# Causal attention with position slopes, then an eight-expert feed-forward layer

A Trainium2 kernel in raw Bass, and a series of changes to it. Each change is traced through the code, then its result is given.

Every engine runs its own instruction stream, and semaphores alone order the streams. For each of eight rows the tensor engine projects transposed halves of the normalised row into PSUM banks 2 to 5 and V tiles into banks 6 and 7, while the scalar and vector engines copy results out and split them into high and low parts. `turn_rows` puts the next row's transposes in banks 0 and 1, and from row `EARLY_FROM` on `max_unit` places the score blocks for row 0's maxima in PSUM as well, which `row_max` reduces into `mx`. Later loops form the attention, choose tokens for each expert by bisection on the router's chances, and run the sorted tiles through the experts.

## The inputs

The reference program's inputs, by name, type and shape:

~~~text
L0_attn_x: float32 [8, 512, 256]
L0_attn_W_kqv: float32 [256, 768]
L0_attn_b_kqv: float32 [768]
L0_attn_W_proj: float32 [256, 256]
L0_attn_b_proj: float32 [256]
L0_attn_slopes: float32 [16]
L0_ffn_Wg: float32 [256, 8]
L0_ffn_W1: float32 [8, 256, 512]
L0_ffn_W2: float32 [8, 512, 256]
~~~

## The kernel

This version passes the check below. Parts that the changes do not touch are left out, as marked.

~~~python
from contextlib import ExitStack
import concourse.bass as bass
from concourse import mybir
F32, F16, BF16 = mybir.dt.float32, mybir.dt.float16, mybir.dt.bfloat16
I32, U32 = mybir.dt.int32, mybir.dt.uint32
ALU = mybir.AluOpType
ACT = mybir.ActivationFunctionType
AX = mybir.AxisListType.X
P = 128
B, S, E, H, D = 8, 512, 256, 16, 16
T = B * S
NT = T // P
TB = S // P
EC = E // P
X, FF = 8, 512
FC = FF // P
CAP = T // X
SLOTS = 8
AHEAD = 4
OUT_BANKS = (4, 5, 0, 1)
HID_BANKS = (2, 3, 6)
HID = len(HID_BANKS)
ROWS_FIRST = 3
TILES = NT + X
WORK = TILES - 1
HG = 4
NG = H // HG
NP = H // 2
WS = 256.0
WQ = 16.0
SCORE = 1.0 / (4.0 * WQ * WQ)
POS = 32.0
SHIFT = 32768.0
NEG = -1e30 / SCORE
FAR_Q = -60000.0
EPS = 1e-5
HALF = 64
R_DATA = 3
BLOCKS = 3
ROWS = BLOCKS * D
R_SHIFT = R_DATA + ROWS
R_FREE = R_SHIFT + 2
QROWS = ROWS + 2
FARS = HALF - R_FREE
FAR = -(-S // (2 * FARS + 1))
MID = 256
VW = D + 1
ROW = 2 * E + 4
BITS = 30
ROUTED = 4
SCATTERS = ((5, 4), (6, 4))
YN = NG + 1
NO_TOKEN = 1 << 20
UNITS = [((0, 3),), ((1, 3),), ((0, 2), (0, 0)), ((1, 2), (1, 0)), ((0, 1), (1, 1))]
NU = len(UNITS)
EARLY_FROM = 5
EARLY = 4 * (B - EARLY_FROM)
EARLY_AT = lambda n, c: 4 * (n - EARLY_FROM) + c
max_bank = lambda u: 6 * (u % 2) if u < EARLY else 2 * (u % 2)
PIECES = [(0, (0,)), (1, (0,)), (0, (1, 3)), (1, (1, 3)), (None, (2,))]
PARTS = [(c, j) for c in range(2) for j in range(len(PIECES))]
NSJ = len(PARTS)
SLOTS_ROW = NSJ * NG
LEAD = 10
STEPS = [(0, u) for u in (1, 8, 15, 22, 29, 36)] + [(n, u) for n in range(1, ROUTED) for u in (2, 8, 14)]
at_slot = lambda n, u: (n + u // SLOTS_ROW, u % SLOTS_ROW // NSJ, u % NSJ)
COUNT_AT = {at_slot(n, u): it for it, (n, u) in enumerate(STEPS)}
TOTAL_AT = {at_slot(n, u + 5): it for it, (n, u) in enumerate(STEPS)}
TAKE_AT = {at_slot(n, u + 6): it for it, (n, u) in enumerate(STEPS)}
assert 2 * len(STEPS) == BITS
UNITS_BY = lambda n, u: min((n * SLOTS_ROW + u + LEAD) // 2, NU * NG * (B - 1))
UNITS_AT = lambda n, u: range(UNITS_BY(n, u) if n + u else 0, UNITS_BY(n, u + 1))
TURN = SLOTS_ROW - LEAD + 1
PROJECT = {(2, 2): (0, (0, 1)), (2, 3): (0, (2, 3)), (2, 5): (1, (0, 1)), (2, 6): (1, (2, 3)),
           (2, 8): (2, (0, 1)), (2, 9): (2, (2, 3)), (3, 3): (3, (0, 1)), (3, 4): (3, (2, 3))}
RESIDUAL = {(2, 4): 0, (2, 7): 1, (3, 0): 2, (3, 5): 3}
W_AT = (0, 512, 1024, 896)
W_ALL = 1280
PIECES_AT = {3: (0,), 6: (1, 2, 3)}
NQ = 4
def layer(nc, x, w_kqv, b_kqv, w_proj, b_proj, slopes, wg, w1, w2, out):
    x_t = x.rearrange("b (t p) e -> b p t e", p=P)
    qk_d = [nc.dram_tensor(f"{n}_parts", [B, 2, r, NP * S], F16, kind="Internal").ap() for n, r in (("k", ROWS), ("q", QROWS))]
    xa_d = nc.dram_tensor("x_plus_attention", [T, E], F32, kind="Internal").ap()
    ws_d = nc.dram_tensor("expert_parts", [X, P, 2, 2, 1024], F16, kind="Internal").ap()
    xs_d = nc.dram_tensor("sorted_rows", [TILES * P, ROW], F16, kind="Internal").ap()
# ... lines 87 to 89 left out
    with ExitStack() as ctx:
        def sb(name, shape, dt):
            return ctx.enter_context(nc.sbuf_tensor(name, shape, dt))
        def sem(name):
            return ctx.enter_context(nc.semaphore(name))
        def sems(name, n=2):
            return [sem(f"{name}{i}") for i in range(n)]
        ps = ctx.enter_context(nc.psum_tensor("ps", [P, 8, 512], F32))
# ... lines 98 to 158 left out
        K_POS, K_ONES = slice(0, 3), slice(32, 34)
        K_FAR, Q_FAR = slice(64, 64 + 2 * FARS), slice(96, 96 + 2 * FARS)
        wk_f = yn[:, :, :].rearrange("p a b -> p (a b)")[:, 0:EC * (3 * E + X)].rearrange("p (k c) -> p k c", k=EC)
        flat = pr_all[:, :, :].rearrange("p a b -> p (a b)")
        at = [0]
        def cut(n_bytes, dt, pattern=None, **dims):
            n = n_bytes // 4
            v = flat[:, at[0]:at[0] + n]
            at[0] += n
            assert at[0] <= 8 * W_ALL
            v = v if dt == F32 else v.bitcast(dt)
            return v.rearrange(pattern, **dims) if pattern else v
# ... lines 171 to 233 left out
        block = ctx.enter_context(nc.Block())
        def after(eng, signal, value):
            if not isinstance(value, int) or value > 0:
                eng.wait_ge(signal, value)
        def wait_apart(eng, signal, value):
            eng.wait_ge(signal, value)
            eng.sem_inc(apart, 1)
        def halves(st, rows):
            return [st[HALF * e + rows.start:HALF * e + rows.stop] for e in range(2)]
        @block.sync
        def _(sp):
# ... lines 245 to 247 left out
            for c in range(4):
                sp.dma_start(bqk[:, c:c + 1], b_kqv[c * P:(c + 1) * P].rearrange("(h d) -> d h", d=D),
                             allow_slow_non_contiguous=True).then_inc(w_in, 16)
            sp.dma_start(sl[0:3, 0, :], slopes.partition_broadcast(3)).then_inc(sl_in, 16)
            sp.wait_ge(const_made, 11)
            for j in range(HG):
# ... lines 254 to 256 left out
            for j in range(HG):
                sp.dma_start(bvs[32 * j:32 * j + D, :, D], b_kqv[2 * E:3 * E].rearrange("(g j d) -> j d g", j=HG, d=D)[j],
                             allow_slow_non_contiguous=True).then_inc(cst_in, 16)
            sp.dma_start(wp[D:D + 1, 0, :], b_proj[None, :]).then_inc(cst_in, 16)
            def constant_rows():
                sp.wait_ge(consts, 1)
                sp.wait_ge(zeros, 4)
                def constants(dst, src):
                    n = dst.shape[0]
                    sp.dma_start(dst, c_rows[src][:, None, :].broadcast_to([n, dst.shape[1], S])).then_inc(rows_in[0], 16)
                for e in range(2):
                    r0 = HALF * e
# ... lines 269 to 274 left out
            def alibi_rows():
                sp.wait_ge(al_made, 2)
                for p in range(2):
                    sp.dma_start(qs[HALF:HALF + 3, p, 1], qs[0:3, 1, 0]).then_inc(rows_in[1], 16)
                sp.wait_ge(rows_in[1], 32)
                sp.dma_start(qs[0:3, 1, 0], qs[0:3, 0, 0]).then_inc(rows_in[2], 16)
            def load_group(n, g):
                p, cs = n % 2, slice(2 * g, 2 * g + 2)
                for e in range(2):
                    for dst, src in ((ks[HALF * e + R_DATA:HALF * e + R_SHIFT, p, cs], qk_d[0]),
                                     (qs[HALF * e + R_DATA:HALF * e + R_FREE, p, e, cs], qk_d[1])):
                        v = src[n, g // 2].rearrange("r (c e n) -> r e c n", e=2, n=S)
                        sp.dma_start(dst, v[:, e, 2 * (g % 2):2 * (g % 2) + 2, :]).then_inc(grp_in[p][g], 16)
            def store_parts(n, c):
                sp.wait_ge(lo_made, 4 * n + c + 1)
                both, again = ((0, 2), (1, 0))[c // 2]
                v = qk_d[c // 2][n, c % 2, :, :]
                sp.dma_start(v[both * D:(both + 2) * D].rearrange("(s d) (h n) -> (d h) s n", s=2, n=S),
                             pt[n % 2][c]).then_inc(parts_out[n % 2][c], 16)
                sp.dma_start(v[again * D:(again + 1) * D].rearrange("d (h n) -> (d h) n", n=S),
                             pt[n % 2][c][:, 0, :]).then_inc(parts_out[n % 2][c], 16)
            def load_x(n):
                sp.dma_start(xr[:, :, :], x_t[n]).then_inc(xr_in, 16)
            for n in range(B):
                if n == 1:
                    sp.wait_ge(const_made, 11)
                    sp.dma_start(qk_d[1][:, :, ROWS:QROWS, :].rearrange("b a r m -> (b a) (r m)"),
                                 empty[0:2 * B, 0:S][:, None, :].broadcast_to([2 * B, 2 * NP, S])).then_inc(zrows_in, 16)
                if n == 3:
                    constant_rows()
# ... lines 305 to 328 left out
            def store_quarter(q):
                x_, a_, j = q // NQ, q % NQ // 2, q % 2
                sp.wait_ge(we_lo, q + 1)
                for part in range(2):
                    sp.dma_start(ws_d[x_, :, part, a_, j * 512:(j + 1) * 512], wq_part[j][part]).then_inc(we_out[j], 16)
            def shift_rows(n):
                sp.wait_ge(c_made, n + 1)
                for e in range(2):
                    for r in range(2):
                        row = HALF * e + R_SHIFT + r
                        sp.dma_start(qs[row:row + 1, n % 2, e].rearrange("p c (t q) -> p (c t) q", q=P),
                                     cc[NP * TB * e:NP * TB * (e + 1), r, :]).then_inc(c_in[n % 2], 16)
            def store_sum(n):
                sp.wait_ge(xadd_made, TB * (n + 1))
                sp.dma_start(xa_t[n], xr[:, :, :]).then_inc(xa_out, 16)
            sp.wait_ge(v_made, NT)
            for q in range(2):
                load_quarter(q)
# ... lines 347 to 350 left out
            for n in range(B):
                for g in range(NG):
# ... lines 353 to 357 left out
                    if n == B - 1 and g == 0:
# ... lines 359 to 361 left out
                        for a_ in range(2):
                            sp.dma_start(w1_sb[:, :, a_, :], ws_d[:, :, a_, 0, :].rearrange("x p w -> p x w")).then_inc(w1_in, 16)
                        sp.wait_ge(s_made, NSJ * NG * (B - 1))
                        sp.dma_start(w2_h, ws_d[:, :, 0, 1, :].rearrange("x p w -> p x w")).then_inc(w2_in, 16)
# ... lines 366 to 375 left out
            def load_rows(s, q):
                sp.dma_start_transpose(out=xT[:, q], in_=xs_d[s * P:(s + 1) * P, 0:2 * E]).then_inc(xT_in[q], 16)
            def load_tokens(s, q):
                sp.dma_start(token[:, q, :], xs_words[s * P:(s + 1) * P, E:E + 2]).then_inc(xs_in[q], 16)
# ... lines 380 to 405 left out
        def _(pool):
            step = [0]
            def mark(ins):
                step[0] += 1
                ins.then_inc(pool_step, 1)
                pool.wait_ge(pool_step, step[0])
# ... lines 412 to 419 left out
            def halves_of_rows(n):
                pool.wait_ge(xn_made, n + 1)
                v = xnp[:, n * TB:(n + 1) * TB, :]
                mark(pool.tensor_copy(v[:, :, 0:E], xn))
                pool.tensor_tensor(v[:, :, E:2 * E], xn, v[:, :, 0:E], ALU.subtract).then_inc(xw_made, 1)
# ... lines 425 to 441 left out
            for p in range(2):
                pool.memset(vt[:, 4 * p:4 * p + 4].rearrange("p b t h w -> p (b t h) w")[:, :, D:VW], 1.0).then_inc(const_made, 1)
            pool.memset(empty[:, :], 0.0).then_inc(const_made, 1)
            pool.memset(thr[:, :], 0.0).then_inc(const_made, 1)
# ... lines 446 to 459 left out
            for p in range(2):
                for e in range(2):
                    pool.memset(qs[:, p, e].rearrange("r c n -> r (c n)").bitcast(F32), 0.0).then_inc(zeros, 1)
            halves_of_rows(3)
            pool.wait_ge(sl_made, 1)
            for e in range(2):
                mark(pool.tensor_copy(qs[0:3, e, 0], sl[0:3, 6, :].rearrange("p (c e) -> p e c", e=2)[:, e][:, :, None]
                                      .broadcast_to([3, NP, S])))
            pool.sem_inc(al_made, 2)
            base = 11
            def ints(pattern, n, b0, out_ap, chan=0):
                mark(pool.iota(iot[:, 0:n], pattern=pattern, base=b0, channel_multiplier=chan))
                mark(pool.tensor_copy(out_ap, iot[:, 0:n]))
# ... lines 473 to 476 left out
            pool.wait_ge(const_made, base)
            mark(pool.memset(seg[:, :, 0:1], 0.0))
            for k in range(BITS // 2):
                for j in range(3):
                    pool.memset(bits[:, k, j:j + 1], (j + 1) << (BITS - 2 - 2 * k)).then_inc(pool_step, 1)
            step[0] += 3 * BITS // 2
            for k in range(SLOTS):
                pool.memset(place[:, k:k + 1], float(X ** k)).then_inc(pool_step, 1)
            step[0] += SLOTS
            mark(pool.memset(empty[:, 2 * E:2 * E + 2].bitcast(I32), NO_TOKEN))
            pool.sem_inc(consts, 1)
            halves_of_rows(4)
            for n in range(5, B):
                halves_of_rows(n)
            def expert_low(q):
                j = q % 2
                pool.wait_ge(we_hi, q + 1)
                pool.tensor_tensor(wq_part[j][1], wq[j], wq_part[j][0], ALU.subtract).then_inc(we_lo, 1)
            def normalise(G):
                pool.wait_ge(rec_made, G + 1)
                if G >= YN:
                    pool.wait_ge(pj_made, TB * ((G - YN) // NG + 1))
                pool.tensor_tensor(yn[:, G % YN, :], ysb[:, G % 2, :], rec_wide[:, :], ALU.mult).then_inc(y_normal, 1)
            def scatter(t):
                pool.indirect_dma_start(out=xs_words, out_offset=bass.IndirectOffsetOnAxis(ap=pos[:, t:t + 1].bitcast(U32), axis=0),
                                        in_=xnp[:, t, :].bitcast(I32), in_offset=None).then_inc(scattered, 16)
            pool.wait_ge(bias_made, 1)
            for q in range(NQ):
                expert_low(q)
            pool.dma_start(xs_words.rearrange("(s p) c -> p s c", p=P),
                           empty[:, :].bitcast(I32)[:, None, :].broadcast_to([P, TILES, ROW // 2])).then_inc(list_init, 16)
            sent = 0
            for n in range(B):
# ... lines 510 to 512 left out
                for g in range(NG):
                    G = NG * n + g
# ... lines 515 to 537 left out
            def tile_c(s, k, q):
                wait_apart(pool, xs_in[q], 16 * (k + 1))
                pool.indirect_dma_start(out=xg[:, q, :], out_offset=None, in_=xa_d,
                                        in_offset=bass.IndirectOffsetOnAxis(ap=token[:, q, 0:1].bitcast(U32), axis=0),
                                        bounds_check=T - 1, oob_is_err=False).then_inc(xg_in[q], 16)
            def scatter_c(s, k, q):
                wait_apart(pool, ob_made, s + 1)
                pool.indirect_dma_start(out=out_rows, out_offset=bass.IndirectOffsetOnAxis(ap=token[:, q, 0:1].bitcast(U32), axis=0),
                                        in_=ob[:, q, :], in_offset=None,
                                        bounds_check=T - 1, oob_is_err=False).then_inc(ob_out[q], 16)
            pool.wait_ge(y_made, NG * B)
# ... lines 549 to 559 left out
                s2 = q + AHEAD
                if s2 < WORK % SLOTS:
                    tile_c(k * SLOTS + s2, k, s2)
                scatter_c(k * SLOTS + q, k, q)
        @block.scalar
        def _(act):
            def root(n):
                act.wait_ge(stats, n + 1)
                act.activation(std[:, :], mv[:, :, 1], ACT.Sqrt, bias=epst[:, 0:1]).then_inc(std_made, 1)
            def take_rows(n):
                act.wait_ge(t_made, n + 1)
                after(act, v_made, 4 * (n - 1))
                for a_ in range(1 if n else 2):
                    act.activation(xt[n % 2][:, a_].rearrange("p k n -> p (k n)"), bank[a_].bitcast(F16),
                                   ACT.Copy).then_inc(t_used, 1)
            for n in (1, 2):
                act.dma_start(xin[n], x_t[n]).then_inc(x_in[n], 16)
            act.wait_ge(const_made, 1)
            act.activation(std[:, 0:1], epst[:, 0:1], ACT.Sqrt, bias=epst[:, 0:1]).then_inc(act_step, 1)
            act.wait_ge(act_step, 1)
            root(0)
            act.wait_ge(w_in, 96)
            for k in range(EC):
                act.activation(w_h[:, k, 0:2 * E].rearrange("p (c d h) -> p c d h", d=D, h=8),
                               wk_f[:, k, 0:2 * E].rearrange("p (c h d) -> p c d h", d=D, h=8),
                               ACT.Copy, scale=WQ).then_inc(w_split, 1)
            act.activation(w_h[:, :, 2 * E:], wk_f[:, :, 2 * E:], ACT.Copy, scale=WS).then_inc(w_split, 1)
            act.activation(bqk[:, :], bqk[:, :], ACT.Copy, scale=WQ).then_inc(act_step, 1)
            act.wait_ge(act_step, 2)
            take_rows(0)
            root(1)
            for n in range(B):
                def hi(c):
                    act.wait_ge(qk_made, 4 * n + c + 1)
                    after(act, parts_out[n % 2][c], 32 * (n // 2))
                    act.activation(pt[n % 2][c][:, 0, :], bank[2 + c], ACT.Identity, bias=bqk[:, c:c + 1]).then_inc(hi_made, 1)
                def copy_v(tiles):
                    for t in tiles:
                        act.wait_ge(v_made, 4 * n + t + 1)
                        vb = bank[6 + t % 2]
                        act.activation(vt[:, n, t, :, 0:D], vb[:, 0:E].rearrange("p (h d) -> p h d", h=H), ACT.Copy, scale=1.0 / WS)
                        act.activation(lg[:, 4 * n + t, :], vb[:, E:E + X], ACT.Copy, scale=1.0 / WS).then_inc(v_used, 1)
                if n < B - 3:
                    act.wait_ge(x_free, n + 1)
                    act.dma_start(xin[n % 3], x_t[n + 3]).then_inc(x_in[n % 3], 16)
                for c in range(4):
                    hi(c)
                if n < EARLY_FROM:
                    copy_v((0, 1))
                if n < B - 1:
                    take_rows(n + 1)
                if n < B - 2:
                    root(n + 2)
                copy_v((2, 3) if n < EARLY_FROM else range(TB))
            act.wait_ge(lg_made, 1)
            act.activation(pe8[:, :, :], lg[:, :, :], ACT.Exp).then_inc(exp8, 1)
            def expert_high(q):
                j = q % 2
                act.wait_ge(we_in[j], 16 * (q // 2 + 1))
                after(act, we_out[j], 32 * (q // 2))
                act.activation(wq_part[j][0], wq[j], ACT.Copy, scale=WS)
                act.activation(wq[j], wq[j], ACT.Copy, scale=WS).then_inc(we_hi, 1)
            def copy_y(G):
                act.wait_ge(y_made, G + 1)
                after(act, y_normal, G - 1)
                act.activation(ysb[:, G % 2, :], bank[6], ACT.Copy).then_inc(y_copied, 1)
            for q in range(NQ):
                expert_high(q)
            for n in range(B):
                for g in range(NG):
                    G = NG * n + g
                    after(act, y_made, G - 1)
                    for k, (c, j) in enumerate(PARTS):
                        v = NSJ * G + k
                        h0, (e, ts) = HG * (g % 2) + 2 * c, PIECES[j]
                        src, c0 = bank[4 + v % 2], W_AT[ts[0]]
                        if e is None:
                            src, dst = src.rearrange("p (e n) -> p e n", e=2), pr_all[:, h0:h0 + 2, c0:c0 + S // 2]
                        else:
                            dst = pr_all[:, h0 + e, c0:c0 + S]
                        act.wait_ge(s_made, v + 1)
                        act.activation(dst, src, ACT.Exp, scale=SCORE).then_inc(exp_made, 1)
                        if k == 8 and G >= 1:
                            copy_y(G - 1)
                        if k == 5 and n < X - 1:
                            expert_high(NQ * (n + 1) + g)
            copy_y(NG * B - 1)
            def gelu(s):
                q = s % HID
                act.wait_ge(h_made, s + 1)
                after(act, hl_made, s - HID + 1)
                act.activation(hg[:, q, :], bank[HID_BANKS[q]], ACT.Gelu, scale=1.0 / WS).then_inc(hg_made, 1)
                act.wait_ge(hg_made, s + 1)
                after(act, o_made, s - HID + 1)
                act.activation(hh[:, q, 0, :], hg[:, q, :], ACT.Copy).then_inc(hh_made, 1)
            for s in range(WORK):
                gelu(s)
        @block.vector
        def _(dve):
            step = [0]
            def mark(ins):
                step[0] += 1
                ins.then_inc(dve_step, 1)
                dve.wait_ge(dve_step, step[0])
            def measure(n):
                dve.wait_ge(x_in[n % 3], 16 * (n // 3 + 1))
                for t in range(TB):
                    last = dve.bn_stats(bst[:, t, :], xin[n % 3][:, t, :])
                mark(last)
                after(dve, std_made, n)
                for t in range(TB):
                    last = dve.bn_aggr(mv[:, t, :], bst[:, t, :])
                last.then_inc(stats, 1)
# ... lines 673 to 694 left out
            measure(1)
            def row_max(n1, g, k):
                u = NU * (NG * n1 + g) + k
                dve.wait_ge(sm_made, u + 1)
                c0, b0 = 0, max_bank(u)
                if k == NU - 1:
                    last = dve.tensor_reduce(mx[:, n1 % 2, :, 2 * g:2 * g + 2, 1],
                                             ps[:, b0:b0 + 2, :].rearrange("p e (c n) -> p e c n", c=2),
                                             AX, ALU.max)
                for c, t in UNITS[k][:0 if k == NU - 1 else None]:
                    w = P * (t + 1)
                    last = dve.tensor_reduce(mx[:, n1 % 2, :, 2 * g + c, t], ps[:, b0:b0 + 2, c0:c0 + w],
                                             AX, ALU.max)
                    c0 += w
                last.then_inc(max_made, 1)
            def slope_parts():
                al = slice(0, 3)
                dve.wait_ge(sl_in, 16)
                dve.wait_ge(const_made, 4)
                mark(dve.tensor_scalar(sl[al, 1, :], sl[al, 0, :], 1.0 / (SCORE * POS), None, ALU.mult))
                for r in range(3):
                    mark(dve.tensor_copy(slb[al, r, :], sl[al, 1 + r, :]))
                    if r < 2:
                        mark(dve.tensor_tensor(sl[al, 2 + r, :], sl[al, 1 + r, :], slb[al, r, :], ALU.subtract))
                mark(dve.tensor_scalar(sl[al, 4, :], slb[al, 0, :], idf[al, 0:1], None, ALU.mult))
                for r in (1, 2):
                    mark(dve.scalar_tensor_tensor(out=sl[al, 4 + r, :], in0=slb[al, r, :], scalar=idf[al, r:r + 1],
                                                  in1=sl[al, 3 + r, :], op0=ALU.mult, op1=ALU.add))
                dve.sem_inc(sl_made, 1)
            for n in range(B):
                if n < B - 1:
                    normal_rows(n + 1)
                if n < B - 2:
                    measure(n + 2)
                for c in range(4):
                    if n >= EARLY_FROM:
                        row_max(0, EARLY_AT(n, c) // NU, EARLY_AT(n, c) % NU)
                    dve.wait_ge(hi_made, 4 * n + c + 1)
                    dve.scalar_tensor_tensor(out=pt[n % 2][c][:, 1, :], in0=bank[2 + c], scalar=bqk[:, c:c + 1],
                                             in1=pt[n % 2][c][:, 0, :], op0=ALU.add, op1=ALU.subtract).then_inc(lo_made, 1)
                if n < B - 1:
                    dve.wait_ge(t_made, n + 2)
                    after(dve, v_made, 4 * n)
                    dve.tensor_copy(xt[(n + 1) % 2][:, 1].rearrange("p k n -> p (k n)"), bank[1].bitcast(F16)).then_inc(t_used, 1)
                if n == 1:
                    slope_parts()
            dve.wait_ge(v_used, NT)
            dve.wait_ge(consts, 2)
            bc = lambda ap: ap[:, :, None].broadcast_to([P, NT, X])
            mark(dve.tensor_reduce(r32[:, 0, :], lg[:, :, :], AX, ALU.max))
            mark(dve.tensor_tensor(lg[:, :, :], lg[:, :, :], bc(r32[:, 0, :]), ALU.subtract))
            dve.sem_inc(lg_made, 1)
            dve.memset(bank[6], 0.0).then_inc(y_zero, 1)
            dve.wait_ge(bias_made, 1)
            dve.tensor_tensor(wp[0:32, 0, :], bank[7][0:32, 0:E], wp[0:32, 0, :], ALU.add).then_inc(wp_made, 1)
            def make_shift(n1):
                dve.wait_ge(ct_made, n1 + 1)
                if n1 >= 1:
                    dve.wait_ge(c_in[(n1 - 1) % 2], 64 * ((n1 - 1) // 2 + 1))
                v = bank[7][0:HALF, 256:256 + P]
                mark(dve.tensor_scalar(cc[:, 0, :], v, -1.0 / SHIFT, None, ALU.mult))
                dve.scalar_tensor_tensor(out=cc[:, 1, :], in0=v, scalar=-1.0 / SHIFT, in1=cc[:, 0, :],
                                         op0=ALU.mult, op1=ALU.subtract).then_inc(c_made, 1)
            def invert(G):
                dve.wait_ge(y_copied, G + 1)
                mark(dve.transpose(yt[:, :, :].rearrange("p b c -> p (b c)"), ysb[:, G % 2, :]))
                mark(dve.reciprocal(rec[:, :], yt[:, :, D]))
                after(dve, y_normal, G)
                dve.transpose(rec_wide[:, :], rec[:, :, None].broadcast_to([P, S // 32, 32])
                              ).then_inc(rec_made, 1)
            def residual(n, t, src):
                dve.wait_ge(xr_in, 16 * (n + 1))
                dve.wait_ge(pj_made, TB * n + t + 1)
                dve.tensor_tensor(xr[:, t, :], src, xr[:, t, :], ALU.add).then_inc(xadd_made, 1)
            for u in range(EARLY, NG * NU):
                row_max(0, u // NU, u % NU)
            make_shift(0)
            dve.wait_ge(exp8, 1)
            mark(dve.tensor_reduce(r32[:, 1, :], pe8[:, :, :], AX, ALU.add))
            mark(dve.reciprocal(r32[:, 2, :], r32[:, 1, :]))
            mark(dve.tensor_tensor(pr[:, :, :].rearrange("p e t -> p t e"), pe8[:, :, :], bc(r32[:, 2, :]), ALU.mult))
            dve.sem_inc(pr_made, 1)
            def turn_back():
                dve.wait_ge(prt_made, 1)
                mark(dve.tensor_copy(prt, bank[7][:, 0:256]))
            def bisect_count(it):
                mark(dve.tensor_tensor(cand[:, :].bitcast(U32), thr[:, :].bitcast(U32).broadcast_to([P, 3]), bits[:, it, :],
                                       ALU.bitwise_or))
                with nc.allow_low_precision("counts up to 256 are exact"):
                    for j, marks in enumerate((hit, gtb, third)):
                        last = dve.tensor_scalar(marks[:, :, :], prt_e, cand[:, j:j + 1], None,
                                                 ALU.is_ge, ALU.add, accum_out=cnt1[:, j:j + 1])
                last.then_inc(cnt_made, 1)
            def bisect_take(it):
                dve.wait_ge(tot_made, it + 1)
                mark(dve.tensor_scalar(acc[:, :], bank[7][:, 384:387], float(CAP), None, ALU.is_ge))
                dve.sem_inc(tot_read, 1)
                for j in range(3):
                    mark(dve.copy_predicated(thr[:, :], acc[:, j:j + 1], cand[:, j:j + 1]))
                if it == BITS // 2 - 1:
                    dve.sem_inc(thr_made, 1)
            e8 = lambda ap: ap[:, :, None].broadcast_to([P, X, NT])
            t32 = lambda ap: ap[:, None, :].broadcast_to([P, X, NT])
            by_t = lambda ap: ap[:, :, :].rearrange("p e t -> p t e")
            TT = lambda *a, **k: mark(dve.tensor_tensor(*a, **k))
            def offsets(dst, k):
# ... lines 801 to 808 left out
            def mark_ties():
                dve.wait_ge(prt_made, 2)
                mark(dve.tensor_copy(thr8[:, :], bank[7][:, 0:P].rearrange("p (e a) -> p e a", e=X)[:, :, 0]))
                TT(gtb[:, :, :], pr[:, :, :], e8(thr8), ALU.is_gt)
                with nc.allow_low_precision("counts up to 32 are exact"):
                    mark(dve.tensor_reduce(cnt[:, :], gtb[:, :, :], AX, ALU.add))
                dve.sem_inc(cnt_made, 1)
                TT(hit[:, :, :], pr[:, :, :], e8(thr8), ALU.is_equal)
            def places_left():
                dve.wait_ge(tot_made, BITS // 2 + 1)
                mark(dve.tensor_scalar(r8[:, 0, :], bank[7][:, 384:384 + X], -1.0, float(CAP), ALU.mult, ALU.add))
                dve.sem_inc(rt_dve, 1)
            def pick():
                offsets(rr[0], 1)
                TT(rr[0][:, :, :], rr[0][:, :, :], e8(r8[:, 0, :]), ALU.is_lt)
                TT(rr[0][:, :, :], rr[0][:, :, :], hit[:, :, :], ALU.mult)
                TT(rr[0][:, :, :], rr[0][:, :, :], gtb[:, :, :], ALU.max)
# ... lines 826 to 833 left out
            def choose():
                TT(rr[1][:, :, :], rr[1][:, :, :], rank8[:, :, :], ALU.mult)
                mark(dve.tensor_reduce(r32[:, 2, :], by_t(rr[1]), AX, ALU.max))
                TT(hit[:, :, :], rr[1][:, :, :], t32(r32[:, 2, :]), ALU.is_equal)
                dve.sem_inc(rt_dve, 1)
            def weigh():
                TT(rr[1][:, :, :], hit[:, :, :], pr[:, :, :], ALU.mult)
                mark(dve.tensor_reduce(r32[:, 3, :], by_t(rr[1]), AX, ALU.max))
                mark(dve.tensor_scalar(r32[:, 3, :], r32[:, 3, :], 1.0 / WS, None, ALU.mult))
                offsets(rr[0], 2)
            def lay_tiles():
                TT(rr[1][:, :, :], e8(r8[:, 2, :]), lim[:, :, :], ALU.is_gt)
                mark(dve.tensor_reduce(r8[:, 3, :], rr[1][:, :, :], AX, ALU.add))
                mark(dve.memset(r8[:, 0, :], 1.0))
                mark(dve.tensor_tensor_scan(r8[:, 4, :], r8[:, 0, :], r8[:, 3, :], 0.0, ALU.mult, ALU.add))
                TT(r8[:, 5, :], r8[:, 4, :], r8[:, 3, :], ALU.subtract)
                mark(dve.tensor_scalar(r8[:, 5, :], r8[:, 5, :], float(P), None, ALU.mult))
# ... lines 851 to 891 left out
            def low(s):
                q = s % HID
                dve.wait_ge(hh_made, s + 1)
                dve.tensor_tensor(hh[:, q, 1, :], hg[:, q, :], hh[:, q, 0, :], ALU.subtract).then_inc(hl_made, 1)
            def combine(s, k, q):
                dve.wait_ge(o_made, s + 1)
                dve.wait_ge(xg_in[q], k * 16 + 16)
                after(dve, ob_out[q], k * 16)
                dve.scalar_tensor_tensor(out=ob[:, q, :], in0=bank[OUT_BANKS[q % len(OUT_BANKS)]][:, 0:E],
                                         scalar=token[:, q, 1:2].bitcast(F32), in1=xg[:, q, :],
                                         op0=ALU.mult, op1=ALU.add).then_inc(ob_made, 1)
# ... lines 903 to 916 left out
        def _(pe):
            pe.wait_ge(const_made, 4)
            def six(out, lhs, rhs):
                terms = [(0, 0), (0, 1), (1, 0)]
                for k in range(EC):
                    for j, (a_, b_) in enumerate(terms):
                        last = pe.matmul(out, lhs(a_, k), rhs(b_, k), start=(k == 0 and j == 0),
                                         stop=(k == EC - 1 and j == 2))
                return last
            def turn_rows(n):
                pe.wait_ge(xw_made, n + 1)
                after(pe, t_used, 2 * n)
                for t in range(TB):
                    for a_ in range(2):
                        for k in range(EC):
                            last = pe.transpose(bank[a_].bitcast(F16)[:, k * S + t * P:k * S + (t + 1) * P],
                                                xnp[:, n * TB + t, (a_ * EC + k) * P:(a_ * EC + k + 1) * P], id16[:, :])
                last.then_inc(t_made, 1)
            def max_unit(n1, g, k):
                u = NU * (NG * n1 + g) + k
                p1 = n1 % 2
                if k == 0:
                    pe.wait_ge(grp_in[p1][g], 64 * (n1 // 2 + 1))
                after(pe, max_made, u - 1)
                for e in range(2):
                    dst, c0 = bank[max_bank(u) + e], 0
                    ends = [P * (t + 1) for _, t in UNITS[k]]
                    total, step = sum(ends), ends[-1]
                    diag = dst[:, total - step * len(ends):total].rearrange("p (a n) -> p a n", n=step)[:, :, step - P:]
                    pe.matmul(diag, idb[:, :], maxmask[:, None, :].broadcast_to([P, len(ends), P]),
                              start=True, stop=False, skip_group_check=True)
                    for (i, t), w in zip(UNITS[k], ends):
                        last = pe.matmul(dst[:, c0:c0 + w], qs[:, p1, e, 2 * g + i, P * t:P * (t + 1)],
                                         ks[:, p1, 2 * g + i, 0:w], start=False, stop=True, skip_group_check=True)
                        c0 += w
                last.then_inc(sm_made, 1)
            def rows_ready():
                pe.wait_ge(rows_in[0], 16 * 8)
                pe.wait_ge(zeros, 4)
                pe.wait_ge(rows_in[1], 32)
                pe.wait_ge(rows_in[2], 16)
                pe.wait_ge(const_made, 11)
            turn_rows(0)
            pe.wait_ge(w_split, 4)
            W = (w_h, w_l)
            for n in range(B):
                pe.wait_ge(t_used, 2 * n + 2)
                xt_n = xt[n % 2]
                if n == EARLY_FROM:
                    rows_ready()
                for c in range(4):
                    if n >= EARLY_FROM:
                        if c % 2:
                            pe.wait_ge(v_used, TB * n)
                        max_unit(0, EARLY_AT(n, c) // NU, EARLY_AT(n, c) % NU)
                    after(pe, lo_made, 4 * (n - 1) + c + 1)
                    six(bank[2 + c], lambda a_, k: W[a_][:, k, c * P:(c + 1) * P],
                        lambda b_, k: xt_n[:, b_, k, :]).then_inc(qk_made, 1)
                if EARLY_FROM <= n < B - 1:
                    pe.wait_ge(max_made, EARLY_AT(n, 2) + 1)
                    turn_rows(n + 1)
                if n >= EARLY_FROM:
                    pe.wait_ge(max_made, EARLY_AT(n, 3) + 1)
                for t in range(TB):
                    if n < EARLY_FROM and t == 2:
                        turn_rows(n + 1)
                    after(pe, v_used, 4 * n + t - 1)
                    six(bank[6 + t % 2][:, 0:E + X], lambda a_, k: xt_n[:, a_, k, t * P:(t + 1) * P],
                        lambda b_, k: W[b_][:, k, 2 * E:3 * E + X]).then_inc(v_made, 1)
            pe.wait_ge(lo_made, 4 * B)
            pe.wait_ge(v_used, NT)
            pe.wait_ge(cst_in, 16 * (2 * HG + 1))
            for g in range(NG):
                last = pe.matmul(bank[7][0:32, 0:E], bvs[:, g, :], wp[:, g, :], start=(g == 0), stop=(g == NG - 1))
            last.then_inc(bias_made, 1)
            pe.wait_ge(y_zero, 1)
            def scores(n, g, k):
                v = NSJ * (NG * n + g) + k
                i, j = PARTS[k]
                p, c, (e, ts) = n % 2, 2 * g + i, PIECES[j]
                if g == 0 and k == 0:
                    pe.wait_ge(c_in[p], 64 * (n // 2 + 1))
                after(pe, exp_made, v - 1)
                dst, c0 = bank[4 + v % 2], 0
                for t in ts:
                    w = S - t * P
                    if e is None:
                        out, rhs = dst.rearrange("p (e n) -> p e n", e=2), qs[:, p, :, c, t * P:S]
                    else:
                        out, rhs = dst[:, c0:c0 + w], qs[:, p, e, c, t * P:S]
                    last = pe.matmul(out, ks[:, p, c, t * P:(t + 1) * P], rhs, start=True, stop=True, skip_group_check=True)
                    c0 += w
                last.then_inc(s_made, 1)
            def with_v(G, blocks):
# ... lines 1011 to 1019 left out
                if t == TB - 1:
                    last.then_inc(y_made, 1)
            def turn_max(n1):
                pe.wait_ge(max_made, NU * NG * (n1 + 1))
                pe.transpose(bank[7][0:HALF, 256:256 + P], mx[:, n1 % 2].rearrange("p e c t -> p (e c t)"),
                             idf[:, :]).then_inc(ct_made, 1)
            def project(n, t, groups, dst, begin=True):
                pe.wait_ge(y_normal, NG * n + groups[-1] + 1)
                for g in groups:
                    last = pe.matmul(dst, yn[:, (NG * n + g) % YN, t * P:(t + 1) * P], wp[:, g, :], start=(begin and g == 0),
                                     stop=(g == NG - 1), skip_group_check=True)
                if groups[-1] == NG - 1:
                    last.then_inc(pj_made, 1)
            def total(it):
                pe.wait_ge(cnt_made, it + 1)
                pe.matmul(bank[7][:, 384:387], own[:, :], cnt1[:, :], start=True, stop=True).then_inc(tot_made, 1)
            def over_limit():
                pe.wait_ge(cnt_made, BITS // 2 + 1)
                pe.matmul(bank[7][:, 384:384 + X], ones[:, :], cnt[:, :], start=True, stop=True).then_inc(tot_made, 1)
            def turn_chances():
                pe.wait_ge(pr_made, 1)
                v = pr[:, :, :].rearrange("p e t -> p (e t)").rearrange("p (m b) -> p m b", b=2)
                for b in range(2):
                    last = pe.transpose(bank[7][:, b * P:(b + 1) * P], v[:, :, b], idf[:, :])
                last.then_inc(prt_made, 1)
            def turn_limits():
                pe.wait_ge(thr_made, 1)
                pe.transpose(bank[7][:, 0:P], thr[:, 0:1].broadcast_to([P, P]), idf[:, :]).then_inc(prt_made, 1)
            pe.wait_ge(wp_made, 1)
            for u in range(EARLY, NG * NU):
# ... lines 1050 to 1052 left out
            def count_marks(k):
                pe.wait_ge(rt_dve, k)
                v = hit[:, :, :].rearrange("p e t -> p (e t)")
                pe.matmul(bank[7][:, 0:256], tri[:, :], v, start=True, stop=True)
                last = pe.matmul(bank[7][:, 256:512], ones[:, :], v, start=True, stop=True)
                last.then_inc(rt_pe, 1)
            for n in range(B):
                for g in range(NG):
                    G = NG * n + g
# ... lines 1062 to 1095 left out
            def experts_of(k):
                return pe.value_load(codes[0:1, bass.ds(k, 1)], min_val=0, max_val=X ** SLOTS - 1)
            def expert(code, j):
                return pe.snap((code // X ** j) % X, min_val=0, max_val=X - 1)
# ... lines 1100 to 1130 left out
            def work_out(s):
                if s < WORK:
                    if s % SLOTS == 0 and s:
                        code[0] = experts_of(s // SLOTS)
                    e[s] = expert(code[0], s % SLOTS)
# ... lines 1136 to 1140 left out
            def last_row(groups):
                for t in range(TB):
                    project(B - 1, t, groups, bank[7 - 2 * (t // 2)][:, t % 2 * E:(t % 2 + 1) * E], begin=(t % 2 == 0))
# ... lines 1144 to 1155 left out
_INS = ['L0_attn_x', 'L0_attn_W_kqv', 'L0_attn_b_kqv', 'L0_attn_W_proj', 'L0_attn_b_proj', 'L0_attn_slopes',
        'L0_ffn_Wg', 'L0_ffn_W1', 'L0_ffn_W2']
def kernel(**inputs):
# ... lines 1159 to 1164 left out
    for name in _INS:
        a = _np.ascontiguousarray(inputs[name])
        arrays[f"in_{name}_dram"] = a
        args.append(nc.dram_tensor(f"in_{name}_dram", a.shape, _mybir.dt.from_np(a.dtype), kind="ExternalInput").ap())
    args.append(nc.dram_tensor("out_0_dram", (B, S, E), _mybir.dt.float32, kind="ExternalOutput").ap())
# ... lines 1170 to 1173 left out
~~~

## The check

Each version is built for the chip and then run in the instruction-level simulator with its race detector on. The run must end, and the outputs must be finite and agree with the reference within bounds. A version can fail by a data race (a PSUM bank conflict among them), a semaphore race, a deadlock, NaN or inf, wrong values, a read of memory that it has not written, or a refusal by the build. The simulator fills memory that was never written with NaN and refuses most reads of bytes that still belong to an earlier tile.

## Change 1, to the kernel above

~~~diff
--- before.py
+++ after.py
@@ -56,7 +56,8 @@
 EARLY_FROM = 5
 EARLY = 4 * (B - EARLY_FROM)
 EARLY_AT = lambda n, c: 4 * (n - EARLY_FROM) + c
-max_bank = lambda u: 6 * (u % 2) if u < EARLY else 2 * (u % 2)
+max_bank = lambda u: 0 if u < EARLY else 2 * (u % 2)
+max_free = lambda u: u if u <= EARLY else u - 1
 PIECES = [(0, (0,)), (1, (0,)), (0, (1, 3)), (1, (1, 3)), (None, (2,))]
 PARTS = [(c, j) for c in range(2) for j in range(len(PIECES))]
 NSJ = len(PARTS)
@@ -604,13 +605,12 @@
                     act.dma_start(xin[n % 3], x_t[n + 3]).then_inc(x_in[n % 3], 16)
                 for c in range(4):
                     hi(c)
-                if n < EARLY_FROM:
-                    copy_v((0, 1))
+                copy_v((0, 1))
                 if n < B - 1:
                     take_rows(n + 1)
                 if n < B - 2:
                     root(n + 2)
-                copy_v((2, 3) if n < EARLY_FROM else range(TB))
+                copy_v((2, 3))
             act.wait_ge(lg_made, 1)
             act.activation(pe8[:, :, :], lg[:, :, :], ACT.Exp).then_inc(exp8, 1)
             def expert_high(q):
@@ -727,11 +727,11 @@
                 if n < B - 2:
                     measure(n + 2)
                 for c in range(4):
-                    if n >= EARLY_FROM:
-                        row_max(0, EARLY_AT(n, c) // NU, EARLY_AT(n, c) % NU)
                     dve.wait_ge(hi_made, 4 * n + c + 1)
                     dve.scalar_tensor_tensor(out=pt[n % 2][c][:, 1, :], in0=bank[2 + c], scalar=bqk[:, c:c + 1],
                                              in1=pt[n % 2][c][:, 0, :], op0=ALU.add, op1=ALU.subtract).then_inc(lo_made, 1)
+                    if n >= EARLY_FROM:
+                        row_max(0, EARLY_AT(n, c) // NU, EARLY_AT(n, c) % NU)
                 if n < B - 1:
                     dve.wait_ge(t_made, n + 2)
                     after(dve, v_made, 4 * n)
@@ -747,6 +747,20 @@
             dve.memset(bank[6], 0.0).then_inc(y_zero, 1)
             dve.wait_ge(bias_made, 1)
             dve.tensor_tensor(wp[0:32, 0, :], bank[7][0:32, 0:E], wp[0:32, 0, :], ALU.add).then_inc(wp_made, 1)
+            def row_max(n1, g, k):
+                u = NU * (NG * n1 + g) + k
+                dve.wait_ge(sm_made, u + 1)
+                c0 = 0
+                if k == NU - 1:
+                    last = dve.tensor_reduce(mx[:, n1 % 2, :, 2 * g:2 * g + 2, 1],
+                                             ps[:, 2 * (u % 2):2 * (u % 2) + 2, :].rearrange("p e (c n) -> p e c n", c=2),
+                                             AX, ALU.max)
+                for c, t in UNITS[k][:0 if k == NU - 1 else None]:
+                    w = P * (t + 1)
+                    last = dve.tensor_reduce(mx[:, n1 % 2, :, 2 * g + c, t], ps[:, 2 * (u % 2):2 * (u % 2) + 2, c0:c0 + w],
+                                             AX, ALU.max)
+                    c0 += w
+                last.then_inc(max_made, 1)
             def make_shift(n1):
                 dve.wait_ge(ct_made, n1 + 1)
                 if n1 >= 1:
@@ -766,8 +780,9 @@
                 dve.wait_ge(xr_in, 16 * (n + 1))
                 dve.wait_ge(pj_made, TB * n + t + 1)
                 dve.tensor_tensor(xr[:, t, :], src, xr[:, t, :], ALU.add).then_inc(xadd_made, 1)
-            for u in range(EARLY, NG * NU):
-                row_max(0, u // NU, u % NU)
+            for g in range(NG):
+                for k in range(NU):
+                    row_max(0, g, k)
             make_shift(0)
             dve.wait_ge(exp8, 1)
             mark(dve.tensor_reduce(r32[:, 1, :], pe8[:, :, :], AX, ALU.add))
@@ -937,7 +952,7 @@
                 p1 = n1 % 2
                 if k == 0:
                     pe.wait_ge(grp_in[p1][g], 64 * (n1 // 2 + 1))
-                after(pe, max_made, u - 1)
+                after(pe, max_made, max_free(u))
                 for e in range(2):
                     dst, c0 = bank[max_bank(u) + e], 0
                     ends = [P * (t + 1) for _, t in UNITS[k]]
@@ -962,23 +977,18 @@
             for n in range(B):
                 pe.wait_ge(t_used, 2 * n + 2)
                 xt_n = xt[n % 2]
-                if n == EARLY_FROM:
-                    rows_ready()
                 for c in range(4):
-                    if n >= EARLY_FROM:
-                        if c % 2:
-                            pe.wait_ge(v_used, TB * n)
-                        max_unit(0, EARLY_AT(n, c) // NU, EARLY_AT(n, c) % NU)
                     after(pe, lo_made, 4 * (n - 1) + c + 1)
                     six(bank[2 + c], lambda a_, k: W[a_][:, k, c * P:(c + 1) * P],
                         lambda b_, k: xt_n[:, b_, k, :]).then_inc(qk_made, 1)
-                if EARLY_FROM <= n < B - 1:
-                    pe.wait_ge(max_made, EARLY_AT(n, 2) + 1)
-                    turn_rows(n + 1)
-                if n >= EARLY_FROM:
-                    pe.wait_ge(max_made, EARLY_AT(n, 3) + 1)
+                    if (n, c) == (EARLY_FROM, 0):
+                        rows_ready()
+                    if n >= EARLY_FROM:
+                        max_unit(0, EARLY_AT(n, c) // NU, EARLY_AT(n, c) % NU)
                 for t in range(TB):
-                    if n < EARLY_FROM and t == 2:
+                    if n < B - 1 and t == 2:
+                        if n >= EARLY_FROM:
+                            pe.wait_ge(max_made, EARLY_AT(n + 1, 0))
                         turn_rows(n + 1)
                     after(pe, v_used, 4 * n + t - 1)
                     six(bank[6 + t % 2][:, 0:E + X], lambda a_, k: xt_n[:, a_, k, t * P:(t + 1) * P],
~~~

The change puts the early score units in banks 0 and 1 after each projection, moves the transposes and V copies to suit, and defines `row_max` again before a loop over all units of row 0. Two things are to be checked: whether banks 0 and 1 pass between `turn_rows` and `max_unit` only once read, and whether each unit is reduced once, from its own bank, with `max_made` counting it once.

The tensor engine enters row n after `t_used` reaches 2n+2, when both copies out of banks 0 and 1 are done. `turn_rows(n + 1)` waits for `max_made` 4 in row 5 and 8 in row 6, which is every unit so far, and each unit up to 12 waits for `max_made` u. In the row loop the banks change hands only after being read.

That loop reduces units 0 to 11 and leaves `max_made` at 12. The new loop over `range(NG)` and `range(NU)` starts again at unit 0. Its `sm_made` waits for units 0 to 11 are already met, so even units read banks 0 and 1 at once. The tensor engine's later loop starts at unit 12: `max_free(12)` is 12, already counted, and `wp_made` was raised before the repeats. The mask matmul of unit 12 writes columns 256 to 511 of bank 0 while a repeat, such as unit 8, reduces bank 0. Nothing orders them: a data race.

The repeats also put stale scores and projections from banks 2 and 3 into `mx`, but those values are used only later.

Verdict: it fails with a data race.

Result: the version failed with a data race.

~~~text
PsumBankConflict: PSUM bank conflict (core 0): PE WRITE(ps) and the earlier DVE READ(ps) both use PSUM bank 0, partitions 0-31, and nothing orders them: the earlier instruction is DVE instruction #193 and engine PE is only synchronized with DVE instructions through #181. Two engines may not access one 2048-byte PSUM bank within the same 32-partition quadrant at the same time, reads included and whether or not their bytes overlap (here partitions 0-127 on DVE and 0-127 on PE): the bank is one single-ported RAM per partition and the hardware does not arbitrate. On trn2 the NEFF runs to completion and NRT reports TRAINIUM_NC_ERROR_TYPE_PSUM_COLLISION (NRT_EXEC_COMPLETED_WITH_ERR, code 1004), a colliding read can return corrupted data and a colliding Activation or DVE write is mostly dropped; measured for every pairing of a PE write, an Activation read or write and a DVE read or write in one block, clean across quadrants and across banks. Order the two with a semaphore wait, or put them on different banks. (neuron-cc's scheduler fences such pairs, in a pass concourse does not run; Tile serializes the accesses to each PSUM bank.)
[cut]
~~~

## Change 2, to the kernel above

~~~diff
--- before.py
+++ after.py
@@ -56,7 +56,8 @@
 EARLY_FROM = 5
 EARLY = 4 * (B - EARLY_FROM)
 EARLY_AT = lambda n, c: 4 * (n - EARLY_FROM) + c
-max_bank = lambda u: 6 * (u % 2) if u < EARLY else 2 * (u % 2)
+max_bank = lambda u: 0 if u < EARLY else 2 * (u % 2)
+max_free = lambda u: u if u <= EARLY else u - 1
 PIECES = [(0, (0,)), (1, (0,)), (0, (1, 3)), (1, (1, 3)), (None, (2,))]
 PARTS = [(c, j) for c in range(2) for j in range(len(PIECES))]
 NSJ = len(PARTS)
@@ -604,13 +605,12 @@
                     act.dma_start(xin[n % 3], x_t[n + 3]).then_inc(x_in[n % 3], 16)
                 for c in range(4):
                     hi(c)
-                if n < EARLY_FROM:
-                    copy_v((0, 1))
+                copy_v((0, 1))
                 if n < B - 1:
                     take_rows(n + 1)
                 if n < B - 2:
                     root(n + 2)
-                copy_v((2, 3) if n < EARLY_FROM else range(TB))
+                copy_v((2, 3))
             act.wait_ge(lg_made, 1)
             act.activation(pe8[:, :, :], lg[:, :, :], ACT.Exp).then_inc(exp8, 1)
             def expert_high(q):
@@ -727,11 +727,11 @@
                 if n < B - 2:
                     measure(n + 2)
                 for c in range(4):
-                    if n >= EARLY_FROM:
-                        row_max(0, EARLY_AT(n, c) // NU, EARLY_AT(n, c) % NU)
                     dve.wait_ge(hi_made, 4 * n + c + 1)
                     dve.scalar_tensor_tensor(out=pt[n % 2][c][:, 1, :], in0=bank[2 + c], scalar=bqk[:, c:c + 1],
                                              in1=pt[n % 2][c][:, 0, :], op0=ALU.add, op1=ALU.subtract).then_inc(lo_made, 1)
+                    if n >= EARLY_FROM:
+                        row_max(0, EARLY_AT(n, c) // NU, EARLY_AT(n, c) % NU)
                 if n < B - 1:
                     dve.wait_ge(t_made, n + 2)
                     after(dve, v_made, 4 * n)
@@ -937,7 +937,7 @@
                 p1 = n1 % 2
                 if k == 0:
                     pe.wait_ge(grp_in[p1][g], 64 * (n1 // 2 + 1))
-                after(pe, max_made, u - 1)
+                after(pe, max_made, max_free(u))
                 for e in range(2):
                     dst, c0 = bank[max_bank(u) + e], 0
                     ends = [P * (t + 1) for _, t in UNITS[k]]
@@ -962,23 +962,18 @@
             for n in range(B):
                 pe.wait_ge(t_used, 2 * n + 2)
                 xt_n = xt[n % 2]
-                if n == EARLY_FROM:
-                    rows_ready()
                 for c in range(4):
-                    if n >= EARLY_FROM:
-                        if c % 2:
-                            pe.wait_ge(v_used, TB * n)
-                        max_unit(0, EARLY_AT(n, c) // NU, EARLY_AT(n, c) % NU)
                     after(pe, lo_made, 4 * (n - 1) + c + 1)
                     six(bank[2 + c], lambda a_, k: W[a_][:, k, c * P:(c + 1) * P],
                         lambda b_, k: xt_n[:, b_, k, :]).then_inc(qk_made, 1)
-                if EARLY_FROM <= n < B - 1:
-                    pe.wait_ge(max_made, EARLY_AT(n, 2) + 1)
-                    turn_rows(n + 1)
-                if n >= EARLY_FROM:
-                    pe.wait_ge(max_made, EARLY_AT(n, 3) + 1)
+                    if (n, c) == (EARLY_FROM, 0):
+                        rows_ready()
+                    if n >= EARLY_FROM:
+                        max_unit(0, EARLY_AT(n, c) // NU, EARLY_AT(n, c) % NU)
                 for t in range(TB):
-                    if n < EARLY_FROM and t == 2:
+                    if n < B - 1 and t == 2:
+                        if n >= EARLY_FROM:
+                            pe.wait_ge(max_made, EARLY_AT(n + 1, 0))
                         turn_rows(n + 1)
                     after(pe, v_used, 4 * n + t - 1)
                     six(bank[6 + t % 2][:, 0:E + X], lambda a_, k: xt_n[:, a_, k, t * P:(t + 1) * P],
~~~

The change puts all early score units in banks 0 and 1, issues each after its projection, and gives every row with a successor its `turn_rows` call at `t == 2`. Two things are to be checked: whether `max_free` and the `max_made` and `t_used` waits keep banks 0 and 1 from being overwritten before they are read, and whether the new orders on the three engines leave no cycle of waits.

Each row from 1 on adds two to `t_used`, one copy of `bank[0]` and one of `bank[1]`, so the wait for 2n+2 means row n's transposes have left both banks before its four units are written. `max_free(u)` is u up to unit 12, so each of these waits for every earlier reduction. `turn_rows(n + 1)` waits for 4 in row 5 and 8 in row 6, all units issued. Unit 13 takes banks 2 and 3, free after `pe.wait_ge(lo_made, 4 * B)`; unit 14 waits for 13, so unit 12 has left banks 0 and 1.

In each column the tensor engine issues the projection, then the unit; the vector engine forms the low part, then reduces. Unit u needs the reduction of u-1, which needs nothing past the previous column. Tiles 0 and 1 need `v_used` 4n-1 and 4n from the row before. The transposes follow, and `take_rows(n + 1)` comes after `copy_v((0, 1))`, whose tiles precede them. Tiles 2 and 3 need 4n+1 and 4n+2, given by those copies. `rows_ready()` only moves later. No wait points forward.

Verdict: it passes the check.

Result: the version passed the check.

## Change 3, to the kernel above

~~~diff
--- before.py
+++ after.py
@@ -593,24 +593,20 @@
                     act.wait_ge(qk_made, 4 * n + c + 1)
                     after(act, parts_out[n % 2][c], 32 * (n // 2))
                     act.activation(pt[n % 2][c][:, 0, :], bank[2 + c], ACT.Identity, bias=bqk[:, c:c + 1]).then_inc(hi_made, 1)
-                def copy_v(tiles):
-                    for t in tiles:
-                        act.wait_ge(v_made, 4 * n + t + 1)
-                        vb = bank[6 + t % 2]
-                        act.activation(vt[:, n, t, :, 0:D], vb[:, 0:E].rearrange("p (h d) -> p h d", h=H), ACT.Copy, scale=1.0 / WS)
-                        act.activation(lg[:, 4 * n + t, :], vb[:, E:E + X], ACT.Copy, scale=1.0 / WS).then_inc(v_used, 1)
                 if n < B - 3:
                     act.wait_ge(x_free, n + 1)
                     act.dma_start(xin[n % 3], x_t[n + 3]).then_inc(x_in[n % 3], 16)
                 for c in range(4):
                     hi(c)
-                if n < EARLY_FROM:
-                    copy_v((0, 1))
-                if n < B - 1:
-                    take_rows(n + 1)
+                    if n < B - 1 and c == 2:
+                        take_rows(n + 1)
                 if n < B - 2:
                     root(n + 2)
-                copy_v((2, 3) if n < EARLY_FROM else range(TB))
+                for t in range(TB):
+                    act.wait_ge(v_made, 4 * n + t + 1)
+                    vb = bank[6 + t % 2]
+                    act.activation(vt[:, n, t, :, 0:D], vb[:, 0:E].rearrange("p (h d) -> p h d", h=H), ACT.Copy, scale=1.0 / WS)
+                    act.activation(lg[:, 4 * n + t, :], vb[:, E:E + X], ACT.Copy, scale=1.0 / WS).then_inc(v_used, 1)
             act.wait_ge(lg_made, 1)
             act.activation(pe8[:, :, :], lg[:, :, :], ACT.Exp).then_inc(exp8, 1)
             def expert_high(q):
~~~

The change moves `take_rows(n + 1)` on the scalar engine between `hi(2)` and `hi(3)`, and copies all four V tiles in one loop after `root(n + 2)`. Two things are to be checked: whether `t_made` can reach the awaited count before `hi(3)` and the row's V copies have run, and whether the `v_used` and `max_made` waits on the tensor engine can still be met in every row.

In rows 0 to 4 the tensor engine issues four projections, tiles 0 and 1, then `turn_rows(n + 1)`. The counts awaited up to there, `lo_made` up to 4n, `v_used` 4n-1 and 4n, `t_used` 2n+2, come from row n-1's passes or, for row 0, from `take_rows(0)`; `xw_made` n+2 comes from `halves_of_rows(n + 1)`, fed by `normal_rows(n + 1)` ahead of the vector engine's column loop. In rows 5 and 6 the transposes precede the tiles and wait for `max_made` `EARLY_AT(n, 2) + 1`. The vector engine calls `row_max` before each column's `hi_made` wait, so column 2's reduction needs no `hi` past `hi(1)`; column 3's `max_unit` needs column 1's reduction and `v_used` 4n, which is row n-1's copies. Thus `t_made` reaches n+2 without `hi(3)` or any V copy of row n.

After `take_rows(n + 1)`, `hi(3)` finds its projection issued. Column 3's reduction needs no `hi` past `hi(2)`, so `EARLY_AT(n, 3) + 1` is reached and the tiles start. `root(n + 2)` needs `measure(n + 2)`, which precedes the vector engine's column loop. Tiles 2 and 3 await `v_used` 4n+1 and 4n+2, the new loop's copies of tiles 0 and 1, which wait only for their own `v_made`. Row 7 has no transposes, and its wait for 12 needs no `hi` past `hi(2)`. Every wait is met.

Verdict: it passes the check.

Result: the version passed the check.

## Change 4, on top of change 2

~~~diff
--- before.py
+++ after.py
@@ -53,7 +53,7 @@
 NO_TOKEN = 1 << 20
 UNITS = [((0, 3),), ((1, 3),), ((0, 2), (0, 0)), ((1, 2), (1, 0)), ((0, 1), (1, 1))]
 NU = len(UNITS)
-EARLY_FROM = 5
+EARLY_FROM = 7
 EARLY = 4 * (B - EARLY_FROM)
 EARLY_AT = lambda n, c: 4 * (n - EARLY_FROM) + c
 max_bank = lambda u: 0 if u < EARLY else 2 * (u % 2)
~~~

The change raises `EARLY_FROM` from 5 to 7, so that only the last row's projections carry early score units and `EARLY` falls from 12 to 4. Two things are to be checked: whether `max_bank`, `max_free` and `row_max` agree on bank and count where units pass from early to late, and whether `rows_ready` and `turn_rows` still come at the right points for rows 5 to 7.

`EARLY` is 4, and both `max_unit` and `row_max` take their bank from `max_bank`: bank 0 for units 0 to 3, then `2 * (u % 2)`. The vector engine reduces units 0 to 3 in row 7 and 4 to 19 in `range(EARLY, NG * NU)`, so `max_made` reaches 4 + 16 = 20, the count `turn_max(0)` awaits. Units 1 to 4 wait for u, which empties banks 0 and 1. Unit 5 waits for 4 and takes banks 2 and 3, free after `lo_made` 32. From unit 6 on, the wait for u-1 covers unit u-2, the last user of the same banks.

In rows 5 and 6 `n >= EARLY_FROM` is false, and no unit has yet used banks 0 and 1. Besides `xw_made`, `turn_rows(6)` and `turn_rows(7)` await only `t_used` 12 and 14, already awaited where rows 5 and 6 begin. Row 7 starts after `t_used` 16, so its transposes are copied out before unit 0 writes. `rows_ready()` runs once, at `(7, 0)`, ahead of unit 0, so the `rows_in` increments it names are all awaited before the program ends.

Verdict: it passes the check.

Result: the version passed the check.
